# A change to a kernel

A Trainium2 kernel in raw Bass. Each change is traced through the code before it is run; then its result is given, and at the end why.

## The inputs

The reference program's inputs, by name, type and shape:

~~~text
x: float32 [10000, 512]
src: int32 [2500]
dst: int32 [2500]
edge_attr_8: float32 [2500, 8]
edge_weight: float32 [2500]
node_vec: float32 [10000]
L0_gnn_ln_g: float32 [512]
L0_gnn_ln_b: float32 [512]
L0_gnn_Wq: float32 [512, 512]
L0_gnn_bq: float32 [512]
L0_gnn_Wk: float32 [512, 512]
L0_gnn_bk: float32 [512]
L0_gnn_Wv: float32 [512, 512]
L0_gnn_bv: float32 [512]
L0_gnn_W1: float32 [512, 512]
L0_gnn_b1: float32 [512]
L0_gnn_W2: float32 [512, 512]
L0_gnn_b2: float32 [512]
L0_ffn_Wr: float32 [512, 4]
L0_ffn_br: float32 [4]
L0_ffn_Wgate: float32 [4, 512, 4]
L0_ffn_bgate: float32 [4, 4]
L0_ffn_W1: float32 [16, 512, 32]
L0_ffn_W3: float32 [16, 512, 32]
L0_ffn_W2: float32 [16, 32, 512]
L1_gnn_W0_1: float32 [512, 512]
L1_gnn_W1_1: float32 [512, 512]
L1_gnn_b1: float32 [512]
L1_gnn_W0_2: float32 [512, 512]
L1_gnn_W1_2: float32 [512, 512]
L1_gnn_b2: float32 [512]
L1_ffn_router_w: float32 [512, 8]
L1_ffn_w1: float32 [8, 512, 32]
L1_ffn_b1: float32 [8, 32]
L1_ffn_w2: float32 [8, 32, 512]
L1_ffn_b2: float32 [8, 512]
L1_ffn_gamma: float32 [8, 512]
L1_ffn_beta: float32 [8, 512]
~~~

## The kernel

This version passes the check below. Parts that the changes do not touch are left out, as marked.

~~~python
from contextlib import ExitStack
import concourse.bass as bass
from concourse import mybir
F32 = mybir.dt.float32
F32R = mybir.dt.float32r
BF16 = mybir.dt.bfloat16
I32 = mybir.dt.int32
ALU = mybir.AluOpType
ACT = mybir.ActivationFunctionType
X_AXIS = mybir.AxisListType.X
P = 128
D = 512
KC = D // P
N = 10000
NG = 20
T = 4
GR = T * P
# ... lines 18 to 23 left out
ET = 20
EG = ET // T
EP = ET * P
HEADS = 8
HD = D // HEADS
# ... lines 29 to 36 left out
LOGITS = 2 * EXPERTS1
# ... lines 38 to 53 left out
class Steps:
    def __init__(self, eng, sem, base=0):
        self.eng, self.sem, self.base, self.n = eng, sem, base, 0
    def __call__(self, ins):
        ins.then_inc(self.sem, 1)
        self.n += 1
        return ins
    def settle(self):
        self.eng.wait_ge(self.sem, self.base + self.n)
    def link(self, ins):
        self(ins)
        self.settle()
# ... lines 66 to 70 left out
    def sb(self, name, shape, dt=F32):
        return self.stack.enter_context(self.nc.sbuf_tensor(f"{self.tag}_{name}", shape, dt, side=self.side))
    def ps(self, name):
        return self.stack.enter_context(self.nc.psum_tensor(f"{self.tag}_{name}", [P, D], F32))
    def sem(self, name):
        self.sems.append(self.nc.alloc_semaphore(name=f"{self.tag}_{name}"))
        return self.sems[-1]
# ... lines 78 to 84 left out
class Ranking:
# ... lines 86 to 105 left out
        for half in range(2):
# ... lines 107 to 111 left out
    def compare_act(self, act_, x, t):
        n = 2 * self.made_before(x, t, "act")
        for half in range(2):
            if n + half:
                act_.wait_ge(self.compared["act"], n + half)
            act_.activation(self.junk["act"], self.row[x][:, half * HALF:half * HALF + HALF].bitcast(F32), ACT.Sign,
                            bias=self.key[x][:, t:t + 1].bitcast(F32), scale=-1.0,
                            accum_out=self.count[x][:, t, half:half + 1]).then_inc(self.compared["act"], 1)
# ... lines 120 to 139 left out
class Softmax:
# ... lines 141 to 173 left out
    def part(self, v, g, n):
# ... lines 175 to 180 left out
        elif n < 3:
            half = slice((n - 1) * GR // 2, n * GR // 2)
# ... lines 183 to 200 left out
class Early:
    def __init__(self, c):
        self.x = [c.sb(f"x{n}", [P, T, D]) for n in range(2)]
        self.wr, self.wr_in = c.sb("wr", [P, KC, P], F32R), c.sb("wr_in", [P, KC, SETS * 4])
# ... lines 205 to 211 stand in the diff
            [c.sem(f"weight_{n}{i}") for i in range(4)] for n in ("in", "high", "low"))
    STATS = 2 * T + 2
    def norm(self, act_, n):
        act_.wait_ge(self.shifted, 2 * n + 2)
        for t in range(T):
            act_.activation(self.x[n][:, t, :], self.x[n][:, t, :], ACT.Identity, bias=self.shift[n][:, t:t + 1],
                            scale=self.gain[n][:, t:t + 1]).then_inc(self.normed, 1)
def attention_phase(nc, a, k, keep, hi, lo):
    with ExitStack() as stack:
# ... lines 221 to 226 left out
        with ExitStack() as inner:
            cr = Core(nc, inner, "rank", side="right")
            r = Ranking(cr, {e: value[:, n, late:late + HALF // 2].bitcast(BF16) for n, e in enumerate(("dve", "act"))})
            r.w12_out = cr.sem("w12_out")
# ... lines 231 to 241 left out
        early = Early(Core(nc, keep, "early", side="right"))
# ... lines 243 to 250 left out
def sort_sources(nc, a, k, r, hi, lo, bias, headsel, headsel2):
    with ExitStack() as stack:
# ... lines 253 to 265 left out
        w12 = stage[0]
# ... lines 267 to 278 left out
        hi_made, split_done = c.sem("hi_made"), c.sem("split_done")
        block = stack.enter_context(nc.Block())
        @block.sync
        def _(sp):
# ... lines 283 to 297 left out
            sp.dma_start(k.rec_s[EP:EP + 1, :], no_slot[0:1, 0:REC_S]).then_inc(stored, 16)
# ... lines 299 to 309 stand in the diff
            pool.iota(numbers[:], pattern=[[2, EP]], base=KEY_BASE + 1, channel_multiplier=0).then_inc(numbered, 1)
            pool.iota(own_numbers[:], pattern=[[2 * P, ET]], base=KEY_BASE, channel_multiplier=2).then_inc(numbered, 1)
            m = Steps(pool, rec_made)
# ... lines 313 to 315 left out
            pool.iota(empty_row[:], pattern=[[0, NT]], base=EP, channel_multiplier=1).then_inc(tails_made, 1)
# ... lines 317 to 323 left out
            s = Steps(pool, made)
# ... lines 325 to 340 left out
            s.link(pool.affine_select(out=k.ident[:], in_=k.ident[:], compare_op=ALU.not_equal, fill=1.0,
                                      base=0, pattern=[[-1, P]], channel_multiplier=1))
            s.link(pool.affine_select(out=headsel[:], in_=headsel[:], compare_op=ALU.is_ge, fill=0.0, base=0,
                                      pattern=[[P, KC], [-HD, HEADS]], channel_multiplier=1))
            s.link(pool.affine_select(out=headsel[:], in_=headsel[:], compare_op=ALU.is_ge, fill=0.0, base=HD - 1,
                                      pattern=[[-P, KC], [HD, HEADS]], channel_multiplier=-1))
            s.link(pool.affine_select(out=headsel2, in_=headsel2, compare_op=ALU.is_ge, fill=0.0, base=0,
                                      pattern=[[1, D]], channel_multiplier=-HD))
            s.link(pool.affine_select(out=headsel2, in_=headsel2, compare_op=ALU.is_ge, fill=0.0,
                                      base=HD - 1, pattern=[[-1, D]], channel_multiplier=HD))
# ... lines 351 to 428 left out
def project_edges(nc, a, k, stack, r, hi, lo, bias, headsel, headsel2, soft, spreads, value):
# ... lines 430 to 432 left out
    st = {x: c.sb(f"st_{x}", [P, T, 6]) for x in "sd"}
    mv = {x: c.sb(f"mv_{x}", [P, T, 2]) for x in "sd"}
    ve = {x: c.sb(f"ve_{x}", [P, T]) for x in "sd"}
    r1 = {x: c.sb(f"r1_{x}", [P, T]) for x in "sd"}
    r2 = {x: c.sb(f"r2_{x}", [P, T]) for x in "sd"}
    shift = {x: c.sb(f"shift_{x}", [P, T]) for x in "sd"}
# ... lines 439 to 444 left out
    w12 = rows["s"]
# ... lines 446 to 454 left out
    stats = {x: c.sem(f"stats_{x}") for x in "sd"}
    pow_done = {x: c.sem(f"pow_done_{x}") for x in "sd"}
    normed = {x: c.sem(f"normed_{x}") for x in "sd"}
    turned = {x: c.sem(f"turned_{x}") for x in "sd"}
    hi_made = {x: c.sem(f"hi_made_{x}") for x in "sd"}
# ... lines 460 to 464 left out
        c.sem(n) for n in ("diagonal_made", "diagonal_summed", "flags_ready"))
    slots_out, slots_in = c.sem("slots_out"), c.sem("slots_in")
    repeats_made, repeated, spreads_made, attr_wide = (
        c.sem(n) for n in ("repeats_made", "repeated", "spreads_made", "attr_wide"))
# ... lines 469 to 472 left out
    by_dve, by_act = ([t for t in range(ET) if r.maker[t] == e] for e in ("dve", "act"))
# ... lines 474 to 490 left out
    def _(pool):
# ... lines 492 to 495 left out
        def power(g, x, n):
            pool.wait_ge(stats[x], NST * g + (4 if n == 0 else 7))
            pool.tensor_tensor((r1, r2)[n][x][:], ve[x][:], k.half_neg[:, 0:T], ALU.pow).then_inc(pow_done[x], 1)
# ... lines 499 to 537 left out
    def statistics(v, g, x, first=0):
        s = Steps(v, stats[x], NST * g)
        s.link(statistics0(v, g, x, range(first, T)))
        for t in range(T):
            ins = v.bn_aggr(mv[x][:, t, :], st[x][:, t, :])
            if t == T - 1:
                s.link(ins)
        var, mean = mv[x][:, :, 1], mv[x][:, :, 0]
        s(v.tensor_scalar(shift[x][:], mean, -1.0, None, ALU.mult))
        s(v.tensor_scalar(ve[x][:], var, 1e-5, None, ALU.add))
        return s
# ... lines 549 to 561 left out
    def split_lo(v, g, x, t):
        v.wait_ge(hi_made[x], 4 * g + t + 1)
        v.tensor_tensor(xl[x][:, :, t * P:t * P + P], bank(g, x, t)[:].rearrange("p (c n) -> p c n", n=P),
                        xh[x][:, :, t * P:t * P + P].bitcast(F32), ALU.subtract).then_inc(lo_made[x], 1)
    @block.vector
    def _(v):
# ... lines 568 to 582 left out
        def compare(g, n):
            if g < 3:
                for t in by_dve[3 * g + n:3 * g + n + 1]:
                    r.compare_dve(v, "d", t)
# ... lines 587 to 605 left out
        for cc in range(KC):
# ... lines 607 to 622 left out
        for g in range(EG):
# ... lines 624 to 635 left out
            for cc in range(KC):
# ... lines 637 to 642 left out
                if not last and cc == 0:
                    s = statistics(v, g + 1, "s")
                if not last and cc == 1:
                    statistics2(v, g + 1, "s", s)
                if not last and cc == 2:
# ... lines 648 to 667 stand in the diff
                if g:
# ... lines 669 to 674 stand in the diff
                    number_ranks(range(10, ET))
        v.wait_ge(score_out, EG + 1)
# ... lines 677 to 680 left out
        def w12_split(cc):
            v.wait_ge(w12_high, cc + 1)
            v.tensor_tensor(lo["wq"][:, cc, :], w12[:, cc, :], hi["wq"][:, cc, :].bitcast(F32), ALU.subtract)\
             .then_inc(w12_low, 1)
        w12_split(0)
        w12_split(1)
        for part in range(4):
            soft.part(v, EG - 1, part)
        w12_split(2)
        w12_split(3)
# ... lines 691 to 693 left out
    def norm(act_, g, x, t):
        if t == 0:
            act_.wait_ge(stats[x], NST * g + NST)
        act_.activation(rows[x][:, t, :], rows[x][:, t, :], ACT.Identity, bias=shift[x][:, t:t + 1],
                        scale=r2[x][:, t:t + 1]).then_inc(normed[x], 1)
    def split_hi(act_, g, x, t):
        act_.wait_ge(turned[x], 4 * g + t + 1 + 4)
        act_.activation(xh[x][:, :, t * P:t * P + P], bank(g, x, t)[:].rearrange("p (c n) -> p c n", n=P),
                        ACT.Copy).then_inc(hi_made[x], 1)
    @block.scalar
    def _(act_):
        def copy_flags(x, i):
# ... lines 706 to 711 stand in the diff
        act_.sem_inc(v_out, 4)
        for t in range(T):
            norm(act_, 0, "s", t)
        for t in range(T):
            split_hi(act_, 0, "s", t)
        for t in range(T):
            norm(act_, 0, "d", t)
        for g in range(EG):
# ... lines 720 to 734 left out
            act_.wait_ge(score_out, g + 1)
            act_.activation(soft.score[:], p_attr[:], ACT.Copy).then_inc(attr_out, 1)
# ... lines 737 to 744 stand in the diff
            for cc in range(KC):
                if not last:
                    split_hi(act_, g + 1, "s", cc)
                if g in flagged and cc == 1:
                    copy_flags(flagged[g], EG - 1)
# ... lines 750 to 765 stand in the diff
        for kc in range(KC):
            last = pe.transpose(bank(g, x, t)[:, kc * P:kc * P + P], rows[x][:, t, kc * P:kc * P + P], k.ident[:])
# ... lines 768 to 774 left out
    def _(pe):
# ... lines 776 to 786 left out
        pe.sem_inc(attr_turned, 1)
        pe.sem_inc(score_done, 2)
        pe.sem_inc(turned["s"], 4)
        pe.sem_inc(turned["d"], 4)
# ... lines 791 to 841 left out
def aggregate_values(nc, a, k, stack, hi, lo, early, soft, spreads, value):
# ... lines 843 to 846 left out
    w12 = hi["wq"], lo["wq"]
# ... lines 848 to 851 left out
    spread, weighted, summed, hi_made, lo_made = (c.sem(n) for n in ("spread", "weighted", "summed", "hi_made", "lo_made"))
# ... lines 853 to 856 left out
    def _(v):
# ... lines 858 to 865 left out
        def low(g, cc):
            v.wait_ge(hi_made, 4 * g + cc + 1)
            v.tensor_tensor(al[g % 2][:, cc, :], value[:, cc, g * GR + 1:g * GR + GR + 1], ah[g % 2][:, cc, :].bitcast(F32),
                            ALU.subtract).then_inc(lo_made, 1)
        statistic = Steps(v, early.stats)
        def statistics(n, part):
            if part < 2:
                v.wait_ge(early.x_in[n], 16)
                for t in range(2 * part, 2 * part + 2):
                    statistic(v.bn_stats(early.st[n][:, t, :], early.x[n][:, t, :]))
                return
            statistic.settle()
            for t in range(T):
                statistic(v.bn_aggr(early.mv[n][:, t, :], early.st[n][:, t, :]))
            statistic.settle()
            statistic(v.tensor_scalar(early.shift[n][:], early.mv[n][:, :, 0], -1.0, None, ALU.mult))
            statistic(v.tensor_scalar(early.ve[n][:], early.mv[n][:, :, 1], 1e-5, None, ALU.add))
            assert statistic.n == early.STATS * (n + 1)
        def scales(n):
            v.wait_ge(early.pow_done, n + 1)
            v.tensor_scalar(early.gain[n][:], early.rs[n][:], 1.0, None, ALU.add).then_inc(early.shifted, 1)
            v.tensor_tensor(early.shift[n][:], early.shift[n][:], early.rs[n][:], ALU.mult).then_inc(early.shifted, 1)
        scan(0, 0)
        for cc in range(1, KC):
# ... lines 890 to 892 left out
        for g in range(EG):
            for t in range(T):
# ... lines 895 to 901 left out
                if g == EG - 1:
                    if t < 2:
                        statistics(0, t)
                    if t == 1:
                        statistics(0, 2)
                    if t >= 2:
                        statistics(1, t - 2)
                    if t == 2:
                        scales(0)
# ... lines 911 to 917 stand in the diff
            for cc in range(KC):
# ... lines 919 to 921 left out
                act_.activation(ah[g % 2][:, cc, :], value[:, cc, g * GR + 1:g * GR + GR + 1], ACT.Copy).then_inc(hi_made, 1)
            for n, source, high, _, _ in coming[g - 1:g] if g else ():
                act_.wait_ge(early.weight_in[n], 16)
                for part in range(KC):
                    act_.activation(high[:, part, :], source[:, part, :], ACT.Copy).then_inc(early.weight_high[n], 1)
        early.norm(act_, 0)
    @block.gpsimd
    def _(pool):
        for n, source, high, low_, _ in coming:
            for part in range(KC):
# ... lines 932 to 940 stand in the diff
            pool.wait_ge(stored[n], 16 + 16 * ET // 2)
# ... lines 942 to 947 stand in the diff
            n, at = 4 * g + cc, slice(g * GR, g * GR + GR)
# ... lines 949 to 953 left out
        def product(g, t):
            pe.wait_ge(row_out, 4 * g + t + 1)
            for cc in range(KC):
# ... lines 957 to 959 left out
                last = split3(pe, po[t % 2][:], (ah[g % 2][:, cc, sl], al[g % 2][:, cc, sl]),
                              (w12[0][:, cc, :], w12[1][:, cc, :]), cc == 0, cc == KC - 1)
            last.then_inc(row_done, 1)
        for cc in range(KC):
# ... lines 964 to 970 left out
    def _(sp):
        for n in range(2):
            sp.sem_inc(stored[n], 16)
        sp.sem_inc(row_out, 2)
        sp.dma_start(k.values[EP:EP + P, :], k.b12[:]).then_inc(empty_rows, 16)
        for n, source, _, _, name in coming:
            sp.dma_start(source, chunks(a[name])).then_inc(early.weight_in[n], 16)
# ... lines 978 to 987 left out
def chunks(source):
    return source.rearrange("(c p) n -> p c n", p=P)
def dense0_phase(nc, a, k, hi, lo, early):
    with ExitStack() as stack:
# ... lines 992 to 996 left out
        val, val_in = early.val, early.val_in
        xf = c.sb("xf", [P, T, D])
        xh, xl = ([c.sb(f"{n}{i}", [P, KC, GR], F32R) for i in range(2)] for n in ("xh", "xl"))
        logit_t = c.sb("logit_t", [2 * SETS * 4, GR])
# ... lines 1001 to 1013 stand in the diff
        expert = c.sb("expert", [P, D])
# ... lines 1015 to 1029 left out
        consts, router_made, expert_made, routed_in = (c.sem(n) for n in ("consts", "router_made", "expert_made", "routed_in"))
# ... lines 1031 to 1033 left out
        means_made, squares_made = c.sem("means_made"), c.sem("squares_made")
        stats = [c.sem(f"stats{n}") for n in range(3)]
        shift_made = [c.sem(f"shift_made{n}") for n in range(2)]
        dev_made = c.sem("dev_made")
        pow_done = [c.sem(f"pow_done{n}") for n in range(3)]
        x0_normed = early.normed
        x1_made, x1_normed, x2_made, y_made = (c.sem(n) for n in ("x1_made", "x1_normed", "x2_made", "y_made"))
# ... lines 1041 to 1047 left out
        NSTAT, NROUTE = 4, 25
# ... lines 1049 to 1054 left out
        def _(sp):
            sp.sem_inc(y_out[0], 16)
            sp.sem_inc(y_out[1], 16)
            sp.dma_start(rbias[:], a["e_br"].broadcast_to([P, SETS * 4])).then_inc(routed_in, 16)
# ... lines 1059 to 1070 left out
            sp.dma_start(w2_stage, chunks(a["e_w2"])).then_inc(w2_in, 16)
# ... lines 1072 to 1078 left out
            sp.wait_ge(slots_in, 16)
            for n in range(2):
# ... lines 1081 to 1094 stand in the diff
                    s.link(pool.affine_select(out=m[:], in_=m[:], compare_op=ALU.is_ge, fill=0.0,
                                              base=HID1 - 1 - off, pattern=[[-1, D]], channel_multiplier=HID1))
            def power(g, n):
                pool.wait_ge(stats[n], NSTAT * g + 4 if n < 2 else 2 * g + 1)
                pool.tensor_tensor(rs[n][:], ve[n][:], k.half_neg[:, 0:T], ALU.pow).then_inc(pow_done[n], 1)
            def gather(g, t):
                pool.wait_ge(x1_made, 4 * g + t + 1)
                gather_values(pool, k, early, g, t)
            def body(i, c_):
                g = i * XS + c_
                if in_range(i, c_, 1) and g:
                    power(g + 1, 1)
                if in_range(i, c_, 2):
                    power(g + 2, 0)
                if in_range(i, c_, -1):
                    power(g - 1, 2)
# ... lines 1111 to 1113 left out
                if g < ET // 2:
                    for t in range(2 * g, 2 * g + 2):
# ... lines 1116 to 1126 stand in the diff
                gather(2, t)
            pool.iota(own_place[:], pattern=[[P, ET]], base=0, channel_multiplier=1).then_inc(place_made, 1)
            pool.wait_ge(place_made, 1)
            bodies(pool, body)
            power(NG - 1, 2)
        def statistics(v, g, u, n, first=0):
            s = Steps(v, stats[n], NSTAT * g)
            for t in range(first, tiles(g)):
                ins = v.bn_stats(st[n][:, t, :], x[u][:, t, :])
            s.link(ins)
            hold(v)
            for t in range(tiles(g)):
                ins = v.bn_aggr(mv[n][:, t, :], st[n][:, t, :])
            s.link(ins)
            s(v.tensor_scalar(shift[n][:], mv[n][:, :, 0], -1.0, None, ALU.mult))
            s(v.tensor_scalar(ve[n][:], mv[n][:, :, 1], 1e-5, None, ALU.add))
        @block.vector
        def _(v):
            v.sem_inc(hidden, 2)
            v.sem_inc(x2_made, 2)
            v.sem_inc(hl_made, 2)
            def constants():
                v.memset(wr[:, :, 2 * SETS * 4:P].bitcast(F32), 0.0).then_inc(router_made, 1)
# ... lines 1150 to 1156 stand in the diff
                if in_range(i, c_, -1):
                    v.wait_ge(x0_normed, 4 * g)
                hold(v)
                for t in range(2):
                    v.bn_stats(st[0][:, t, :], x[c_ % XS][:, t, :])
            def front0(i, c_, whole=True):
                if whole:
                    front0_begin(i, c_)
                statistics(v, i * XS + c_, c_ % XS, 0, 2)
            def front0_end(g):
                v.wait_ge(pow_done[0], g + 1)
                v.tensor_scalar(gain[:], rs[0][:], 1.0, None, ALU.add).then_inc(shift_made[0], 1)
                v.tensor_tensor(shift[0][:], shift[0][:], rs[0][:], ALU.mult).then_inc(shift_made[0], 1)
            def front1_begin(i, c_):
                g = i * XS + c_
                v.wait_ge(x1_made, 4 * g + tiles(g) + 4)
# ... lines 1173 to 1177 left out
            def front1(i, c_):
                statistics(v, i * XS + c_, c_ % XS, 1, 2)
            def front1_end(g):
                v.wait_ge(pow_done[1], g + 1)
                v.tensor_tensor(shift[1][:], shift[1][:], rs[1][:], ALU.mult).then_inc(shift_made[1], 1)
# ... lines 1183 to 1202 left out
            def add(g, u, t):
                v.wait_ge(x0_normed, 4 * g + t + 1)
                v.wait_ge(val_in[t], 16 * g + 16)
                v.tensor_tensor(x[u][:, t, :], x[u][:, t, :], val[:, t, :], ALU.add).then_inc(x1_made, 1)
# ... lines 1207 to 1239 left out
            def routing(g, between):
                s = Steps(v, route, NROUTE * g)
                def link(ins):
                    s.link(ins)
                    if s.n in between:
                        between[s.n]()
                        s.settle()
# ... lines 1247 to 1284 left out
            def body(i, c_):
                g, u, u2, n1 = i * XS + c_, c_ % XS, (c_ + 2) % XS, (c_ + 1) % 2
# ... lines 1287 to 1294 stand in the diff
                    low(g + 1, n1, 0)
                low_hidden(g, 0)
                if front:
# ... lines 1298 to 1300 left out
                if front:
# ... lines 1302 to 1305 left out
                if behind:
                    back_variance(i, c_ - 1)
                if front:
                    front0_end(g + 2)
                low_hidden(g, 1)
                if behind:
# ... lines 1312 to 1318 left out
                if front:
                    for t in range(tiles(g + 2)):
                        add(g + 2, u2, t)
                    front1_begin(i, c_ + 2)
                scale_gate(g, 3)
# ... lines 1324 to 1329 stand in the diff
                back(g, u, 2)
# ... lines 1331 to 1357 stand in the diff
            bodies(v, body)
# ... lines 1359 to 1363 left out
        def _(act_):
            def norm0(g, u, t):
                if t == 0:
                    act_.wait_ge(shift_made[0], 2 * g + 2)
                act_.activation(x[u][:, t, :], x[u][:, t, :], ACT.Identity, bias=shift[0][:, t:t + 1],
                                scale=gain[:, t:t + 1]).then_inc(x0_normed, 1)
            def norm1(g, u):
                act_.wait_ge(shift_made[1], g + 1)
                for t in range(tiles(g)):
                    act_.wait_ge(turned, 4 * g + t + 1)
                    act_.activation(xf[:, t, :], x[u][:, t, :], ACT.Identity, bias=shift[1][:, t:t + 1],
                                    scale=rs[1][:, t:t + 1]).then_inc(x1_normed, 1)
# ... lines 1376 to 1400 left out
            def squares(i, c_, ts=range(T)):
# ... lines 1402 to 1405 left out
                for t in ts:
                    act_.activation(squared[:, t, :], x[u][:, t, :], ACT.Square, bias=less_mean[:, t:t + 1],
                                    accum_out=square_sum[:, t:t + 1]).then_inc(squares_made, 1)
            def finish(g, u, t):
                if t == 0:
                    act_.wait_ge(stats[2], 2 * g + 2)
                act_.wait_ge(y_out[t % 2], 32 * g + 16 * (t // 2) + 16)
                act_.activation(y[:, t % 2, :], x[u][:, t, :], ACT.Identity, bias=shift[2][:, t:t + 1],
                                scale=rs[2][:, t:t + 1]).then_inc(y_made, 1)
            def body(i, c_):
                g, n1 = i * XS + c_, (c_ + 1) % 2
                u, u1, u2 = (c_ - 1) % XS, (c_ + 1) % XS, (c_ + 2) % XS
                front, mid, behind = in_range(i, c_, 2), in_range(i, c_, 1), in_range(i, c_, -1)
# ... lines 1419 to 1435 left out
                if behind:
                    finish(g - 1, u, 0)
                if front:
# ... lines 1439 to 1443 left out
                if front:
# ... lines 1445 to 1448 left out
                if behind:
                    finish(g - 1, u, 1)
# ... lines 1451 to 1465 stand in the diff
            act_.activation(w["w2"][0][:], w2_stage, ACT.Copy).then_inc(w2_high, 1)
            bodies(act_, body)
            squares(0, NG - 1, range(tiles(NG - 1)))
            for t in range(tiles(NG - 1)):
                finish(NG - 1, (NG - 1) % XS, t)
        @block.tensor
        def _(pe):
            pe.sem_inc(turned, 4)
            pe.sem_inc(down_done, 4)
            pe.sem_inc(mix_turned, 1)
# ... lines 1476 to 1594 left out
def messages(nc, k, tag, source, weight, jobs, table, beside, empty_rows=False):
    with ExitStack() as stack:
# ... lines 1597 to 1606 left out
        scaled, turned, summed, hi_made, lo_made, done, row_out = (
# ... lines 1608 to 1751 left out
def conv_phase(nc, a, k, prep, w11):
    with ExitStack() as stack:
# ... lines 1754 to 1758 left out
        consts, w12_in, w12_high, w12_low = (c.sem(n) for n in ("consts", "w12_in", "w12_high", "w12_low"))
# ... lines 1760 to 1784 left out
        added = c.sem("added")
# ... lines 1786 to 1856 left out
        def _(v):
# ... lines 1858 to 1898 left out
            for n in range(2):
                half = slice(2 * n, 2 * n + 2)
# ... lines 1901 to 1991 left out
def expert_weights(nc, a, k, c, ci, x):
# ... lines 1993 to 2000 left out
    x.square = c.sb("square", [P, EXPERTS1])
# ... lines 2002 to 2018 left out
    arrived, chain, consts, turned, gram_done, square_done, zeroed = (
        ci.sem(n) for n in ("arrived", "chain", "consts", "turned", "gram_done", "square_done", "zeroed"))
# ... lines 2021 to 2041 left out
    def constants(pool):
# ... lines 2043 to 2046 left out
        def band(m, base, pattern, mult, width):
            s.link(pool.affine_select(out=m, in_=m, compare_op=ALU.is_ge, fill=0.0, base=base,
                                      pattern=pattern, channel_multiplier=mult))
            s.link(pool.affine_select(out=m, in_=m, compare_op=ALU.is_ge, fill=0.0, base=width - 1 - base,
                                      pattern=[[-q, n] for q, n in pattern], channel_multiplier=-mult))
# ... lines 2052 to 2056 left out
        s(pool.affine_select(out=x.earlier[:], in_=x.earlier[:], compare_op=ALU.is_gt, fill=0.0, base=0,
                             pattern=[[1, EXPERTS1], [-1, EXPERTS1]], channel_multiplier=0))
# ... lines 2059 to 2090 left out
        elif n in (3, 4):
# ... lines 2092 to 2097 left out
        elif n in (5, 6):
# ... lines 2099 to 2101 left out
        elif n in (7, 8):
# ... lines 2103 to 2158 left out
        elif n in (13, 14):
# ... lines 2160 to 2196 left out
def dense1_phase(nc, a, k, ex, out):
    with ExitStack() as stack:
# ... lines 2199 to 2207 left out
        own_sum, less_mean, square_sum, ve, rs, spread_sq = (
            c.sb(n, [P, T]) for n in ("own_sum", "less_mean", "square_sum", "ve", "rs", "spread_sq"))
        pair = [c.sb(f"pair{n}", [P, T, 2]) for n in range(XS)]
        base = [c.sb(f"base{n}", [P, T, LOGITS]) for n in range(2)]
# ... lines 2212 to 2218 left out
        msq, var2, rs2 = c.sb("msq", [P, T]), c.sb("var2", [P, T, 2]), c.sb("rs2", [P, T, 2])
# ... lines 2220 to 2224 left out
        coef_t = c.sb("coef_t", [P, GR], F32R)
        pu, pq = ([c.ps(f"{n}{i}") for i in range(2)] for n in ("pu", "pq"))
# ... lines 2227 to 2233 stand in the diff
        relu_done, gains, affine, summed = (c.sem(n) for n in ("relu_done", "gains", "affine", "summed"))
        means, squares_made, stats, pow_done, shifted, normed = (
            c.sem(n) for n in ("means", "squares_made", "stats", "pow_done", "shifted", "normed"))
# ... lines 2237 to 2254 left out
        def later(i, c_):
            return in_range(i, c_, -1)
# ... lines 2257 to 2285 left out
        def _(pool):
# ... lines 2287 to 2294 left out
            def power(g):
                pool.wait_ge(stats, g + 1)
                pool.tensor_tensor(rs[:], ve[:], k.half_neg[:, 0:T], ALU.pow).then_inc(pow_done, 1)
            def power2(g):
                pool.wait_ge(vars_, NVAR * g + NVAR)
                pool.tensor_tensor(rs2[:].rearrange("p t n -> p (t n)"), var2[:].rearrange("p t n -> p (t n)"),
                                   k.half_neg[:, 0:T * 2], ALU.pow).then_inc(pow2_done, 1)
            def body(i, c_):
# ... lines 2303 to 2305 left out
                if in_range(i, c_, 2):
                    power(g + 2)
# ... lines 2308 to 2311 left out
            power(0)
            gather(0, 2)
            power(1)
            bodies(pool, body)
        @block.scalar
        def _(act_):
# ... lines 2318 to 2325 stand in the diff
                g, u = i * XS + c_, c_ % XS
                act_.wait_ge(y_in[u][t], i * 16 + 16 * (c_ // XS + 1))
                if t == 0:
                    act_.wait_ge(gains, g + 1)
                act_.activation(x3[u][:, t, :], x3[u][:, t, :], ACT.Copy, scale=gain[:, t:t + 1]).then_inc(affine, 1)
# ... lines 2331 to 2341 stand in the diff
                g, u = i * XS + c_, c_ % XS
                if t == 0:
                    act_.wait_ge(shifted, NSHIFT * g + 2)
                if later(i, c_):
                    act_.wait_ge(turned, 4 * g - 4 + t + 1)
                act_.activation(xf[:, t, :], x3[u][:, t, :], ACT.Identity, bias=pair[u][:, t, 1:2],
                                scale=pair[u][:, t, 0:1]).then_inc(normed, 1)
# ... lines 2349 to 2367 left out
            def body(i, c_):
                g, n, n1 = i * XS + c_, c_ % 2, (c_ + 1) % 2
                front, mid, main, behind = (in_range(i, c_, ahead) for ahead in (2, 1, 0, -1))
# ... lines 2371 to 2401 left out
                if front:
# ... lines 2403 to 2405 left out
                    square(i, c_ + 2, 1)
                if mid and tiles(g + 1) == T:
                    high(g + 1, n1, 3)
                if behind:
                    weighted_high(g - 1, 1)
                if front:
                    square(i, c_ + 2, 2)
                    if tiles(g + 2) == T:
                        square(i, c_ + 2, 3)
                if mid:
                    small_copy(g + 1)
                elif main:
                    small_copy(g + 1)
                if in_range(i, c_, 3):
                    for t in range(tiles(g + 3)):
                        half(i, c_ + 3, t)
# ... lines 2422 to 2431 stand in the diff
                high(0, 0, t - 1)
            high(0, 0, T - 1)
            for t in range(T):
                half(0, 1, t)
            small_copy(0)
            for t in range(T):
                square(0, 1, t)
            for t in range(T):
                half(0, 2, t)
            bodies(act_, body)
        @block.vector
        def _(v):
            v.sem_inc(mul_done, 16)
            v.memset(parts[:, :, 3 * TERMS:P].bitcast(F32), 0.0).then_inc(consts, 1)
            v.memset(terms[:, :, TERMS - 1:TERMS], 1.0).then_inc(consts, 1)
            for n in range(2):
                v.memset(base[n][:, :, 0:EXPERTS1], 0.0).then_inc(consts, 1)
                v.memset(place[:, n, :], float(n)).then_inc(consts, 1)
            v.wait_ge(consts, 6)
# ... lines 2451 to 2458 left out
            def mean_of(i, c_):
                g = i * XS + c_
                v.wait_ge(relu_done, 4 * g + tiles(g))
                if later(i, c_):
                    v.wait_ge(squares_made, 4 * g)
                    v.wait_ge(shifted, NSHIFT * g)
                v.tensor_scalar(less_mean[:], own_sum[:], -1.0 / D, None, ALU.mult).then_inc(means, 1)
            def sum_(i, c_, t):
                g, n, u = i * XS + c_, c_ % 2, c_ % XS
                v.wait_ge(affine, 4 * g + t + 1)
                v.wait_ge(relu_done, 4 * g + t + 1)
                v.tensor_tensor(x3[u][:, t, :], x3[u][:, t, :], own[n][:, t, :], ALU.add).then_inc(summed, 1)
            def variance_of(i, c_):
                g = i * XS + c_
                v.wait_ge(squares_made, 4 * g + tiles(g))
                if later(i, c_):
                    v.wait_ge(pow_done, g)
                v.tensor_scalar(ve[:], square_sum[:], 1.0 / D, 1e-5, ALU.mult, ALU.add).then_inc(stats, 1)
# ... lines 2477 to 2502 left out
            def logits_of(g, n):
                v.wait_ge(small_turned, g + 1)
                if not (isinstance(g, int) and g == 0):
                    v.wait_ge(vars_, NVAR * g)
                    v.wait_ge(route, NROUTE * g)
                v.tensor_tensor(logit[:], small()[:, :, 0:LOGITS], base[n][:], ALU.add).then_inc(logit_made, 1)
            def routing(g, n):
                s = Steps(v, route, NROUTE * g)
                choice = logit[:, :, 0:EXPERTS1]
                pairs = [P, T, EXPERTS1, EXPERTS1]
                v.wait_ge(logit_made, g + 1)
                s.link(v.tensor_reduce(top[:], choice, X_AXIS, ALU.max))
                s(v.tensor_tensor(prob[:], choice, wide(top[:]), ALU.subtract))
                s.link(v.tensor_tensor(wins[:], choice.unsqueeze(2).broadcast_to(pairs),
                                       choice.unsqueeze(3).broadcast_to(pairs), ALU.subtract))
                s.link(v.tensor_tensor(wins[:], wins[:], ex.earlier[:].unsqueeze(1).broadcast_to(pairs), ALU.is_gt))
                s.link(v.tensor_reduce(rank[:], wins[:], X_AXIS, ALU.add))
                s(v.tensor_tensor(chosen[n][:], rank[:].unsqueeze(2).broadcast_to(S4),
                                  place[:].unsqueeze(1).broadcast_to(S4), ALU.is_equal))
                v.wait_ge(exp_done, g + 1)
                s.link(v.scalar_tensor_tensor(gate[n][:], rank[:], 1.0, prob[:], ALU.is_le, ALU.mult))
                s.link(v.tensor_reduce(total[:], gate[n][:], X_AXIS, ALU.add))
                s.link(v.reciprocal(total[:], total[:]))
                s.link(v.tensor_tensor(gate[n][:], gate[n][:], wide(total[:]), ALU.mult))
                assert s.n == NROUTE
# ... lines 2528 to 2562 left out
            def finish(i, c_, t):
                g, u = i * XS + c_, c_ % XS
                v.wait_ge(x_done, 4 * g + t + 1)
                if later(i, c_):
                    v.wait_ge(out_done[t], 16 * g)
                v.tensor_tensor(res[:, t, :], x3[u][:, t, :], pox[t][:], ALU.mult).then_inc(mul_done, 1)
                v.wait_ge(one_done, 4 * g + t + 1)
                v.wait_ge(mul_done, 8 * g + 2 * t + 1 + 16)
                v.tensor_tensor(res[:, t, :], res[:, t, :], po1[t][:], ALU.add).then_inc(mul_done, 1)
            def body(i, c_):
                g, n, n1 = i * XS + c_, c_ % 2, (c_ + 1) % 2
                front, mid, main, behind = (in_range(i, c_, ahead) for ahead in (2, 1, 0, -1))
# ... lines 2575 to 2610 left out
                if behind:
                    weighted_low(g - 1, 1)
                if front:
# ... lines 2614 to 2617 left out
                if behind:
                    finish(i, c_ - 1, 0)
                if main:
                    variance(g, n)
                if mid:
                    logits_of(g + 1, n1)
                if behind:
                    for t in range(1, tiles(g - 1)):
# ... lines 2626 to 2633 stand in the diff
            shifts(0, 0)
            for t in range(T):
                low(0, 0, t)
# ... lines 2637 to 2645 stand in the diff
            pe.wait_ge(consts, 6)
            def turn(g, t):
                pe.wait_ge(normed, 4 * g + t + 1)
# ... lines 2649 to 2720 left out
            def body(i, c_):
                g, n, n1 = i * XS + c_, c_ % 2, (c_ + 1) % 2
                mid, main, behind = (in_range(i, c_, ahead) for ahead in (1, 0, -1))
# ... lines 2724 to 2780 left out
        k.w12 = dram("w12", [D, D])
# ... lines 2782 to 2784 left out
        k.half_neg = c.sb("half_neg", [P, 32])
# ... lines 2786 to 2851 left out
~~~

## The check

Each version is built for the chip and then run in the instruction-level simulator with its race detector on. The run must end, and the outputs must be finite and agree with the reference within bounds. A version can fail by a data race, a semaphore race, a deadlock, NaN or inf, wrong values, a read of memory that it has not written, or a refusal by the build. The simulator fills memory that was never written with NaN and refuses most reads of bytes that still belong to an earlier tile.

## Change 1, to the kernel above

~~~diff
--- before.py
+++ after.py
@@ -205,7 +205,10 @@
         self.st, self.mv = ([c.sb(f"{n}{i}", [P, T, w]) for i in range(2)] for n, w in (("st", 6), ("mv", 2)))
         self.ve, self.rs, self.shift, self.gain = (
             [c.sb(f"{n}{i}", [P, T]) for i in range(2)] for n in ("ve", "rs", "shift", "gain"))
-        self.stats, self.pow_done, self.shifted, self.normed = (c.sem(n) for n in ("stats", "pow_done", "shifted", "normed"))
+        self.st1, self.mv1 = c.sb("sum_st", [P, T, 6]), c.sb("sum_mv", [P, T, 2])
+        self.ve1, self.rs1, self.shift1 = (c.sb(n, [P, T]) for n in ("sum_ve", "sum_rs", "sum_shift"))
+        self.stats, self.pow_done, self.shifted, self.normed, self.added = (
+            c.sem(n) for n in ("stats", "pow_done", "shifted", "normed", "added"))
         self.x_in = [c.sem(f"x_in{n}") for n in range(2)]
         self.val, self.val_in = c.sb("val", [P, T, D]), [c.sem(f"val_in{t}") for t in range(T)]
         self.weight_in, self.weight_high, self.weight_low = (
@@ -299,11 +302,11 @@
             sp.dma_start(k.rec_d[EP:EP + 1, :], no_slot[0:1, 0:REC_D]).then_inc(stored, 16)
             for x in "sd":
                 sp.dma_start(k.slots[x].rearrange("(p n) o -> p (n o)", p=P), empty_row[:]).then_inc(stored, 16)
-            sp.wait_ge(hi_made, 4 * KC)
-            sp.dma_start(chunks(k.w12), w12[:]).then_inc(r.w12_out, 16)
             sp.wait_ge(stored, 16 * 4)
             sp.wait_ge(scattered, ET * 16)
             sp.dma_start(k.rec["s"][:], k.rec_s[0:EP, :].rearrange("(t p) w -> p t w", p=P)).then_inc(sorted_in, 16)
+            sp.wait_ge(hi_made, 4 * KC)
+            sp.dma_start(chunks(k.w12), w12[:]).then_inc(r.w12_out, 16)
             sp.wait_ge(sorted_in, 16)
         @block.gpsimd
         def _(pool):
@@ -648,20 +651,20 @@
                     statistics3(v, g + 1, "s", s)
                 if g and cc:
                     soft.part(v, g - 1, cc - 1)
-                if cc >= 2:
-                    compare(g, cc - 2)
+                if cc == 2:
+                    compare(g, 0)
             if last:
                 soft.part(v, g - 1, 3)
             else:
-                compare(g, 2)
                 split_lo(v, g + 1, "s", 0)
             v.wait_ge(attr_out, g + 1)
             v.wait_ge(score_done, 4 * g + 4 + 2)
             v.tensor_tensor(soft.score[:], p_score[:], soft.score[:], ALU.mult).then_inc(score_out, 1)
             if not last:
                 widen(g + 1)
+                compare(g, 1)
+                split_lo(v, g + 1, "s", 1)
                 statistics0(v, g + 1, "d", range(2))
-                split_lo(v, g + 1, "s", 1)
                 s = statistics(v, g + 1, "d", 2)
                 split_lo(v, g + 1, "s", 2)
                 statistics2(v, g + 1, "d", s)
@@ -669,6 +672,7 @@
                     soft.part(v, g - 1, 3)
                 statistics3(v, g + 1, "d", s)
                 split_lo(v, g + 1, "s", 3)
+                compare(g, 2)
                 if g == 1:
                     number_ranks(range(0, 10))
                 if g == 2:
@@ -706,6 +710,9 @@
             n = i + EG * "sd".index(x)
             act_.wait_ge(diagonal_summed, n + 1)
             act_.activation(same[x][:, i * GR + 1:(i + 1) * GR + 1], pk[n % 2][:], ACT.Copy).then_inc(flags_ready, 1)
+        def compare(g, i):
+            if g < 3 and 4 * g + i < len(by_act):
+                r.compare_act(act_, "d", by_act[4 * g + i])
         def w12_split(cc):
             act_.wait_ge(w12_in, 16)
             act_.activation(hi["wq"][:, cc, :], w12[:, cc, :], ACT.Copy).then_inc(w12_high, 1)
@@ -737,8 +744,8 @@
             for i in range(KC):
                 if g in flagged:
                     copy_flags(flagged[g], i)
-                if g < 3 and 4 * g + i < len(by_act):
-                    r.compare_act(act_, "d", by_act[4 * g + i])
+                if i < 3:
+                    compare(g, i)
             if not last:
                 for t in range(T):
                     norm(act_, g + 1, "s", t)
@@ -750,16 +757,18 @@
                 act_.wait_ge(v_done, 4 * g + cc + 1)
                 act_.activation(value[:, cc, g * GR + 1:g * GR + GR + 1], pp[cc % 2][:], ACT.Identity,
                                 bias=bias[:, 2, cc:cc + 1]).then_inc(v_out, 1)
+                if cc == 0:
+                    compare(g, 3)
                 if not last and cc == KC - 1:
                     for t in range(T):
                         norm(act_, g + 1, "d", t)
                 if last and cc == 0:
                     soft.high(act_, g - 1)
-                if last and cc < 2:
-                    w12_split(2 * cc)
-                    w12_split(2 * cc + 1)
-                if last and cc == 2:
+                if last and cc == 1:
                     soft.exponents(act_, EG - 1)
+                if last and cc in (0, 2):
+                    w12_split(cc)
+                    w12_split(cc + 1)
         soft.high(act_, EG - 1)
     def turn(pe, g, x, t):
         pe.wait_ge(normed[x], 4 * g + t + 1)
@@ -911,7 +920,25 @@
             if g < EG - 1:
                 low(g + 1, KC - 1)
         statistics(1, 2)
+        for t in range(T):
+            v.wait_ge(early.normed, t + 1)
+            v.wait_ge(early.val_in[t], 16)
+            v.tensor_tensor(early.x[0][:, t, :], early.x[0][:, t, :], early.val[:, t, :], ALU.add).then_inc(early.added, 1)
+            if t:
+                v.wait_ge(early.added, t)
+                statistic(v.bn_stats(early.st1[:, t - 1, :], early.x[0][:, t - 1, :]))
+        v.wait_ge(early.added, T)
+        statistic(v.bn_stats(early.st1[:, T - 1, :], early.x[0][:, T - 1, :]))
+        statistic.settle()
+        for t in range(T):
+            statistic(v.bn_aggr(early.mv1[:, t, :], early.st1[:, t, :]))
+        statistic.settle()
+        statistic(v.tensor_scalar(early.shift1[:], early.mv1[:, :, 0], -1.0, None, ALU.mult))
+        statistic(v.tensor_scalar(early.ve1[:], early.mv1[:, :, 1], 1e-5, None, ALU.add))
         scales(1)
+        v.wait_ge(early.pow_done, 3)
+        v.tensor_tensor(early.shift1[:], early.shift1[:], early.rs1[:], ALU.mult).then_inc(early.shifted, 1)
+        v.wait_ge(early.shifted, 5)
     @block.scalar
     def _(act_):
         for g in range(EG):
@@ -932,9 +959,10 @@
                 pool.wait_ge(early.weight_high[n], part + 1)
                 pool.tensor_tensor(low_[:, part, :], source[:, part, :], high[:, part, :].bitcast(F32), ALU.subtract)\
                     .then_inc(early.weight_low[n], 1)
-        for n in range(2):
+        def power(n, out, source):
             pool.wait_ge(early.stats, early.STATS * (n + 1))
-            pool.tensor_tensor(early.rs[n][:], early.ve[n][:], k.half_neg[:, 0:T], ALU.pow).then_inc(early.pow_done, 1)
+            pool.tensor_tensor(out[:], source[:], k.half_neg[:, 0:T], ALU.pow).then_inc(early.pow_done, 1)
+        power(0, early.rs[0], early.ve[0])
         for n, _, _, _, _ in coming:
             pool.wait_ge(early.weight_low[n], KC)
         for n in range(2):
@@ -942,6 +970,8 @@
         pool.wait_ge(empty_rows, 16)
         for t in range(T):
             gather_values(pool, k, early, 0, t)
+        power(1, early.rs[1], early.ve[1])
+        power(2, early.rs1, early.ve1)
     @block.tensor
     def _(pe):
         def spread_weights(g, cc):
@@ -1001,13 +1031,12 @@
         act_out = c.sb("act_out", [P, 2, GR])
         hh, hl = (c.sb(n, [P, KC, GR], F32R) for n in ("hh", "hl"))
         y = c.sb("y", [P, 2, D])
-        st = [c.sb(f"st{n}", [P, T, 6]) for n in range(2)]
-        mv = [c.sb(f"mv{n}", [P, T, 2]) for n in range(2)]
+        st, mv = [c.sb("st0", [P, T, 6]), early.st1], [c.sb("mv0", [P, T, 2]), early.mv1]
         row_sum, less_mean, square_sum = (c.sb(n, [P, T]) for n in ("row_sum", "less_mean", "square_sum"))
         squared = c.sb("squared", [P, T, D], BF16)
-        ve = [c.sb(f"ve{n}", [P, T]) for n in range(3)]
-        rs = [c.sb(f"rs{n}", [P, T]) for n in range(3)]
-        shift = [c.sb(f"shift{n}", [P, T]) for n in range(3)]
+        ve = [c.sb("ve0", [P, T]), early.ve1, c.sb("ve2", [P, T])]
+        rs = [c.sb("rs0", [P, T]), early.rs1, c.sb("rs2", [P, T])]
+        shift = [c.sb("shift0", [P, T]), early.shift1, c.sb("shift2", [P, T])]
         gain = c.sb("gain", [P, T])
         rbias = c.sb("rbias", [P, SETS * 4])
         before = c.sb("before", [P, 4, 4])
@@ -1081,14 +1110,15 @@
                 sp.wait_ge(y_out[n], 16 + 16 * (NT // 2 - n))
         @block.gpsimd
         def _(pool):
+            s = Steps(pool, consts)
+            def order_constant():
+                s.link(pool.memset(before[:], 1.0))
+                s(pool.affine_select(out=before[:], in_=before[:], compare_op=ALU.is_gt, fill=0.0, base=0,
+                                     pattern=[[1, 4], [-1, 4]], channel_multiplier=0))
             def constants():
-                s = Steps(pool, consts)
-                s(pool.memset(before[:], 1.0))
                 s(pool.memset(expert[:], 0.25))
                 s(pool.memset(expert2[:], 0.25))
                 s.settle()
-                s(pool.affine_select(out=before[:], in_=before[:], compare_op=ALU.is_gt, fill=0.0, base=0,
-                                     pattern=[[1, 4], [-1, 4]], channel_multiplier=0))
                 for m, off in ((expert, 0), (expert2, EXPERTS0 * HID1)):
                     s.link(pool.affine_select(out=m[:], in_=m[:], compare_op=ALU.is_ge, fill=0.0, base=off,
                                               pattern=[[1, D]], channel_multiplier=-HID1))
@@ -1116,11 +1146,12 @@
                         pool.indirect_dma_start(k.slots["d"][:, :], bass.IndirectOffsetOnAxis(ap=k.slot_at[:, t:t + 1], axis=0),
                                                 own_place[:, t:t + 1], None, bounds_check=NPAD - 1,
                                                 oob_is_err=False).then_inc(slots_out, 16)
-            pool.sem_inc(x1_made, 4)
+            pool.sem_inc(x1_made, 8)
             pool.sem_inc(pow_done[0], 2)
+            pool.sem_inc(pow_done[1], 1)
+            order_constant()
             for t in range(T):
                 gather(1, t)
-            power(0, 1)
             constants()
             power(1, 1)
             for t in range(T):
@@ -1150,7 +1181,6 @@
                 v.tensor_tensor(fold[:], k.ident[0:2 * SETS * 4, 0:SETS * 4],
                                 k.ident[0:2 * SETS * 4, SETS * 4:2 * SETS * 4], ALU.add).then_inc(router_made, 1)
                 v.memset(parts[:, :, 2 * EXPERTS0:P].bitcast(F32), 0.0).then_inc(router_made, 1)
-                v.wait_ge(routed_in, 16)
             def front0_begin(i, c_):
                 g = i * XS + c_
                 v.wait_ge(x_in[c_ % XS], i * 16 + 16 * (c_ // XS + 1))
@@ -1287,8 +1317,7 @@
                 front, mid, behind = in_range(i, c_, 2), in_range(i, c_, 1), in_range(i, c_, -1)
                 if behind:
                     back_mean(i, c_ - 1)
-                if mid and g:
-                    front1(i, c_ + 1)
+                if mid:
                     front1_end(g + 1)
                 chunk(g, 0)
                 if mid:
@@ -1324,6 +1353,8 @@
                 low_hidden(g, 3)
                 if mid:
                     routing(g + 1, {6: lambda: back(g, u, 0), 10: lambda: back(g, u, 1)})
+                    if front:
+                        front1(i, c_ + 2)
                 else:
                     back(g, u, 0)
                     back(g, u, 1)
@@ -1331,27 +1362,18 @@
                 if tiles(g) == T:
                     back(g, u, 3)
             v.sem_inc(stats[0], 2 * NSTAT)
+            v.sem_inc(stats[1], NSTAT)
             v.sem_inc(shift_made[0], 4)
+            v.sem_inc(shift_made[1], 1)
             constants()
-            add(0, 0, 0)
-            for t in range(T):
-                if t < T - 1:
-                    add(0, 0, t + 1)
-                v.wait_ge(x1_made, 4 + t + 1)
-                if t < T - 1:
-                    v.bn_stats(st[1][:, t, :], x[0][:, t, :])
-            statistics(v, 0, 0, 1, T - 1)
-            front1_end(0)
-            add(1, 1, 0)
-            add(1, 1, 1)
             for t in range(T):
                 low(0, 0, t)
-            add(1, 1, 2)
-            add(1, 1, 3)
+            v.wait_ge(routed_in, 16)
+            v.wait_ge(consts, 2)
+            routing(0, {6: lambda: (add(1, 1, 0), add(1, 1, 1)), 10: lambda: (add(1, 1, 2), add(1, 1, 3))})
             front1_begin(0, 1)
             front1(0, 1)
             v.wait_ge(consts, 8)
-            routing(0, {4: lambda: front1_end(1)})
             v.tensor_tensor(expert_r[:], expert[:], expert2[:], ALU.add).then_inc(expert_made, 1)
             v.wait_ge(w2_high, 1)
             v.tensor_tensor(w["w2"][1][:], w2_stage, w["w2"][0][:].bitcast(F32), ALU.subtract).then_inc(w2_low, 1)
@@ -1451,15 +1473,16 @@
                 tanh(g, 3)
                 if behind:
                     finish(g - 1, u, 2)
-                    finish(g - 1, u, 3)
                 if mid:
                     logits_copy(g + 1)
+                if behind:
+                    finish(g - 1, u, 3)
                 split(g, 3)
                 if mid:
                     softmax_exp(g + 1)
-            early.norm(act_, 1)
             norm1(0, 0)
             high(0, 0, T - 1)
+            early.norm(act_, 1)
             logits_copy(0)
             softmax_exp(0)
             act_.wait_ge(w2_in, 16)
@@ -2227,7 +2250,7 @@
         ptr, psm, pb, px = (c.ps(n) for n in ("ptr", "psm", "pb", "px"))
         pox, po1 = [pu[0], pb, pq[0], pb], [pu[1], px, pq[1], px]
         NSHIFT, NCOEF, NVAR, NROUTE, EXP_STEP = 5, 8, 4, 10, 2
-        consts = c.sem("consts")
+        consts, first_means = c.sem("consts"), c.sem("first_means")
         y_in, own_in = k.y_in, k.own_in
         msg_in = [[c.sem(f"msg_in{n}{t}") for t in range(T)] for n in range(2)]
         out_done = [c.sem(f"out_done{t}") for t in range(T)]
@@ -2318,8 +2341,10 @@
             def half(i, c_, t):
                 g, n = i * XS + c_, c_ % 2
                 act_.wait_ge(msg_in[n][t], i * 32 + 16 * (c_ // 2 + 1))
-                if t == 0 and later(i, c_):
-                    act_.wait_ge(means, g)
+                if t == 0 and g == 1:
+                    act_.wait_ge(first_means, T)
+                elif t == 0 and g:
+                    act_.wait_ge(means, g - 1)
                 act_.activation(own[n][:, t, :], own[n][:, t, :], ACT.Relu, scale=0.5,
                                 accum_out=own_sum[:, t:t + 1]).then_inc(relu_done, 1)
             def scale_y(i, c_, t):
@@ -2331,11 +2356,12 @@
             def square(i, c_, t):
                 g, u = i * XS + c_, c_ % XS
                 act_.wait_ge(summed, 4 * g + t + 1)
-                if t == 0:
-                    act_.wait_ge(means, g + 1)
-                    if later(i, c_):
-                        act_.wait_ge(shifted, NSHIFT * g)
-                        act_.wait_ge(squares_made, 4 * g)
+                if g == 0:
+                    act_.wait_ge(first_means, t + 1)
+                elif t == 0:
+                    act_.wait_ge(means, g)
+                    act_.wait_ge(shifted, NSHIFT * g)
+                    act_.wait_ge(squares_made, 4 * g)
                 act_.activation(squared[:, t, :], x3[u][:, t, :], ACT.Square, bias=less_mean[:, t:t + 1],
                                 accum_out=square_sum[:, t:t + 1]).then_inc(squares_made, 1)
             def norm(i, c_, t):
@@ -2422,10 +2448,11 @@
             for n in range(2):
                 for t in range(T):
                     scale_y(0, n, t)
-            for t in range(T):
+            half(0, 0, 0)
+            for t in range(1, T):
                 half(0, 0, t)
-            for t in range(T):
-                square(0, 0, t)
+                square(0, 0, t - 1)
+            square(0, 0, T - 1)
             norm(0, 0, 0)
             for t in range(1, T):
                 norm(0, 0, t)
@@ -2626,8 +2653,9 @@
                         finish(i, c_ - 1, t)
             gains_of(0, 0)
             gains_of(0, 1)
-            mean_of(0, 0)
             for t in range(T):
+                v.wait_ge(relu_done, t + 1)
+                v.tensor_scalar(less_mean[:, t:t + 1], own_sum[:, t:t + 1], -1.0 / D, None, ALU.mult).then_inc(first_means, 1)
                 sum_(0, 0, t)
             gains_of(0, 2)
             variance_of(0, 0)
@@ -2637,9 +2665,9 @@
             mean_of(0, 1)
             for t in range(T):
                 sum_(0, 1, t)
-            logits_of(0, 0)
             variance_of(0, 1)
             shifts(0, 1)
+            logits_of(0, 0)
             bodies(v, body)
         @block.tensor
         def _(pe):
~~~

### Trace

1. Hunks in order.
- Early: `sum_st`, `sum_mv`, three `[P, T]` buffers, semaphore `added`.
- sort_sources: the `k.w12` store moves behind the `k.rec` load.
- Edge phase, vector: compares 1 and 2 move later. Scalar: compare 3 moves to value `cc == 0`; `exponents` moves ahead of splits 2 and 3.
- aggregate_values: `x[0] + val`, its statistics and `shift1` move in; Pool gets `power(2, ...)`, and `power(1, ...)` moves behind the gathers.
- dense0: set 1 of `st, mv, ve, rs, shift` aliases early; counts are preloaded; constants split; `front1` moves ahead; the prologue changes; `finish(..., 3)` and `early.norm(act_, 1)` move.
- dense1: `first_means` per tile; `means` falls by one; `logits_of(0, 0)` moves.

2. Space: the early buffers add 96 + 32 + 3 * 16 = 176 bytes per partition, before padding, to a longer lifetime. dense0 drops the same amount. The total cannot be formed from printed lines.

3. sort_sources. Could the sync queue now block itself? The new order is `wait_ge(scattered, ET * 16)`, load, `wait_ge(hi_made, 4 * KC)`, store. Neither printed wait depends on the store, and the store keeps its `hi_made` wait. The consumer of `r.w12_out` is left out, but its increment is still issued in this block.

4. Edge compares. The junk for "dve" is `value[:, 0, late:...]`, so does the late `compare(2, 2)` meet the scalar write of `value[:, 0, 1537:2049]` at g = 3? That write waits `v_done` >= 13. The scalar engine's `score_out` >= 4 is met by vector work before this compare, so it does not order it. Between them stand the group-3 vector splits for "d", which the tensor engine needs before the group's scores and which are issued after the compare; the exact lines are left out. The "act" junk is written only by the scalar engine, which also writes `value[:, 1, ...]`.

5. Compare counts: g = 0, 1, 2 give dve indices 0..8 and act indices 4g..4g+3 as far as `len(by_act)` reaches, in the same order per engine as before, so `made_before` stays right. `number_ranks(range(0, 10))` at g = 1 could wait for act compare 3, now behind `v_done` >= 1. The vector engine has by then issued all `split_lo(2, "s", ...)`, so no printed line makes the tensor engine wait on the ranks.

6. Last group on scalar: cc 0 gives `soft.high(g-1)` and splits 0, 1; cc 1 gives exponents; cc 2 gives splits 2, 3. Vector order is split 0, 1, `soft.part` x4, split 2, 3. The parts need exponents, which no longer follow splits 2 and 3. If exponents wait for vector's `score_out`, vector reaches it after `soft.part(v, g-1, 3)`, needing nothing from scalar cc 1. The products use `pp[cc % 2]`, and cc 0 and cc 1 are both released before exponents, so the tensor engine can run on too.

7. Early statistics. STATS is 2 * 4 + 2 = 10; two rounds give 20. The new code adds 4 `bn_stats`, 4 `bn_aggr` and 2 `tensor_scalar`, reaching 30, which `power(2, ...)` waits for. `bn_stats` of tile t - 1 follows `wait_ge(early.added, t)`; tile 3 follows `added` >= 4. `settle` stands before the aggregates and before the scalars. `shift1` is multiplied after `pow_done` >= 3, which implies 30, so the read of `shift1` and `rs1` is ordered.

8. Is there a cycle? The vector adds wait `early.normed` (scalar `early.norm(act_, 0)`, needing `shifted` >= 2 from `scales(0)`, issued earlier) and `val_in[t]`. Pool issues the gathers after `power(0)`, needing stats 10, and weight work needing scalar splits. `power(1)` used to precede the gathers; nothing in the adds needs it. Pool's `stored[n]` waits concern rows of groups already processed on vector. `scales(1)` then finds `pow_done` 2. No cycle.

9. dense0 `x1_made`: Pool adds 8, formerly 4 plus four adds. `gather(1, t)` waits 5..8 and overwrites `val`, whose readers finished under `added` >= 4 in the earlier block. `gather(2, t)` waits 9..12, met by `add(1, 1, t)`. `front1_begin(0, 1)` waits 12 = 8 + 4. `add(1, ...)` waits `x0_normed` 5..8, and `early.normed` holds 4 before `early.norm(act_, 1)`.

10. Other preloads: `stats[1]` starts at 4; `front1(0, 1)` has base 4 and makes 8; `power(1, 1)` waits 4 + 4 = 8. `pow_done[1]` starts at 1 and becomes 2; `front1_end(1)` in body 0 waits 2. `shift_made[1]` starts at 1 for `norm1(0, 0)` and becomes 2.

11. Can prologue queues block? Scalar: norm1, high, early.norm(1), logits_copy, softmax_exp. Vector: low, then routing(0) with adds at 6 and 10, needing what scalar issues and `gather(1)`. Pool: order constant, gather 1, constants, `power(1, 1)`, needing front1 after routing. Vector's `consts` >= 8 is reached before that power. `before` is counted by memset 1 and select 2; the later memsets run behind on each Q7 core, so 2 means the select has completed. Expert constants bring 4, then 8. `routed_in` is waited before routing, where the bias is used.

12. `front1` ahead of time. In body g it writes `shift[1]`, `ve[1]` for g + 2 while `norm1(g + 1)` reads `shift[1]`. The call follows `routing(g + 1, ...)`, whose logits come from xf of all tiles of g + 1, so the norm has finished. `ve[1]` was read by `power(g + 1, 1)`, waited by `front1_end(g + 1)`. The next `rs[1]` write waits these new statistics, hence also follows. Middle g = 7: base 36, power(9, 1) waits 40. Last: g = NG - 3 does group 19; `mid` without `front` at 18 only ends it. `st[1]` tiles 0, 1 come from `front1_begin(i, c_ + 2)` of the same body.

13. `finish(g - 1, u, 3)` behind `logits_copy(g + 1)`: the copy depends on group g + 1, and finish feeds the store. No loop appears.

14. dense1. `first_means` t + 1 follows `relu_done` t + 1, and `square(0, 0, t)` waits both it and `summed`. `half(0, 1, 0)` waits 4, covering the reads of `own_sum`. `mean_of(0, 1)` makes `means` 1; square of g = 1 waits 1, half of g = 2 waits 1; g = 10 waits 10 and 9. `less_mean` is rewritten only after `squares_made` >= 4.

15. `g == 0` in `square` could misbehave on a symbolic g, as `logits_of` uses `isinstance(g, int)`. dense0 evaluates `range(2 * g, 2 * g + 2)` in its body, suggesting unrolled integers; `bodies` is left out.

16. `logits_of(0, 0)` after `variance_of(0, 1)`: the latter waits `squares_made` 8, issued after `small_copy(0)`, which needs no logit. `shifts(0, 1)` needs `power(1)` on Pool. Scalar `half(0, 2, 0)` needs `means` 1 and its `msg_in` count. No queue waits for the first logit before the loop in printed lines.

17. Weighing: all traced counts agree and no cycle closes. The riskiest new access is the early rewrite of `shift[1]` by `front1(i, c_ + 2)`, closed by `routing(g + 1, ...)` before it. Remaining doubt lies in the junk inside `value`, in space, and in hidden users of `means`. The forecast is a pass.

Verdict before the run: it passes the check (chance of passing: 79 in 100).

### Result

The version failed with a data race.

~~~text
RaceCondition: Single-core race (core 0)
WRITE(qkv_st_s) without proper synchronization with prior op READ(prep_stage0) that updates rank_w12_out to 16, but this WRITE only waited on rank_w12_out >= 0. The prior op is SDMA packets on HWDGE queue of SP (qSPDynamicHW) engines 0,1,2,3,4,5,6,7,8,9,10,11,12,13,14,15 (#23 on engine 0).
Prior Instruction I-79 :  SP DMACopy wait:S[prep_hi_made]>=16 out=[dt.float32@w12_set:[[512, 128], [65536, 4], [1, 512]]] in=[dt.float32@prep_stage0_set:[[2048, 128], [512, 4], [1, 512]]] queue=qSPDynamicHW mode=Copy oob_is_err=True cce_op=AluOpType.bypass single_packet=False ant_dge_precooked=True  update:S[rank_w12_out]+=16
Current Instruction I-864 : DVE BNStats wait:S[rank_rows_in_s0]>=16 out=[dt.float32@qkv_st_s_set:[[24, 128], [1, 6]]] in=[dt.float32@rank_rows_s_set:[[2048, 128], [1, 512]]] 
~~~

## Trying a fix

The message names the vector engine's `BNStats` into `qkv_st_s`, which waits only `rank_rows_in_s0` >= 16, and I-79, the store of `w12[:]` (`prep_stage0`), which raises `rank_w12_out` to 16 after waiting `prep_hi_made` >= 16, that is `4 * KC`. The new tile overlaps the freed staging bytes. Before the change the store stood ahead of the `k.rec["s"]` load in the same rings, so `sorted_in` >= 16 implied that its reads were over. The swapped lines put the store last; `sorted_in` then says nothing about it. Step 3 checked only for blocking. One cure here is to let the block end only after those reads do. A closing wait for `r.w12_out` supplies that for every later writer of the bytes, whereas a wait before `bn_stats` guards one.

~~~diff
--- before.py
+++ after.py
@@ -309,4 +309,5 @@
             sp.dma_start(chunks(k.w12), w12[:]).then_inc(r.w12_out, 16)
             sp.wait_ge(sorted_in, 16)
+            sp.wait_ge(r.w12_out, 16)
         @block.gpsimd
         def _(pool):
~~~

The sync engine now leaves the block only after all 16 increments of the store, so its reads precede whatever the end of the block orders; the old closing wait on `sorted_in` likely relied on the same ordering. The load still goes out before the `hi_made` wait. The store needs nothing after the block, so no cycle appears, and no space or count changes. The remaining risk is a hidden later fault, chiefly the junk inside `value` or a left-out wait. Chance of passing: 80 in 100.

The patched version passed the check.

The run confirms that the closing wait cures the reported race; the patched version was not run on a chip. The load still goes first. What the wait gives up is any overlap of the store's tail with the next phase. No printed line shows that the end of the block holds the other engines back until the sync engine leaves it; the cure rests on that, and the passing run bears it out. "guards one" is too narrow: a wait before `bn_stats` would also hold back every later vector instruction, and another engine only where that engine waits for the vector engine. That the load ran "in the same rings" on all 16 engines is likely, not printed.

## Why change 1 failed

The deciding rule: memory that a DMA issued by the sync engine reads may be overwritten by a compute engine only after a wait that covers the DMA's reads. Its own full completion count is one such wait. A later DMA's full count is another where the later DMA runs on the same queue of every engine that the earlier one uses, since there the later write follows the earlier read. That second form likely protected these lines before the change.

A chip could also be harmed, since statistics written early enough would be stored as part of `k.w12`; no printed line rules it out, and it was not run.

The trace in hindsight. Step 3 visited the right hunk and closed on "its increment is still issued in this block", treating the store solely as the producer of `k.w12`. An increment orders nothing until somebody waits on it, and the store is also a reader of `stage[0]`, memory that is released at the end of `sort_sources`.

The printed hunk was enough to raise the doubt: the last DMA issued is the store, and the only wait behind it counts a load issued earlier. `w12 = stage[0]` and the stack scope suggest that the source is temporary, and `project_edges` allocates new buffers; the line that allocates `stage` is left out, but the message shows that `qkv_st_s` reuses its bytes. Step 17 then wrongly called the `shift[1]` rewrite the riskiest new access and kept its doubts for `value`, space and `means`, so the lifetime of the store's source was never weighed.

To carry over. When a DMA is moved behind another on its queue, find which later completion wait used to cover it, and check that its own full semaphore count, or another wait that covers its reads, still stands before its SBUF source is reused.
